# A change to a kernel

A Trainium2 kernel in raw Bass. Each change is traced through the code before it is run; then its result is given, and at the end why.

## The inputs

From the reference program:

~~~python
kernel_name = 'mk_xattn_ffn_d1_seqx_r4_8e1ab7'
~~~

The reference program's inputs, by name, type and shape:

~~~text
x: float32 [64, 256, 256]
ctx_1024: float32 [64, 120, 256]
L0_xattn_Wq: float32 [256, 256]
L0_xattn_bq: float32 [256]
L0_xattn_Wk: float32 [256, 256]
L0_xattn_bk: float32 [256]
L0_xattn_Wv: float32 [256, 256]
L0_xattn_bv: float32 [256]
L0_xattn_ln_gamma: float32 [256]
L0_xattn_ln_beta: float32 [256]
L0_ffn_gate_w: float32 [16, 256]
L0_ffn_expert_w: float32 [16, 256, 256]
L0_ffn_expert_b: float32 [16, 256]
~~~

## The kernel

This version passes the check below. Parts that the changes do not touch are left out, as marked.

~~~python
from contextlib import ExitStack
import concourse.bass as bass
from concourse import mybir
F32 = mybir.dt.float32
F32R = mybir.dt.float32r
BF16 = mybir.dt.bfloat16
I32 = mybir.dt.int32
U32 = mybir.dt.uint32
ALU = mybir.AluOpType
ACT = mybir.ActivationFunctionType
AX_X = mybir.AxisListType.X
P = 128
NB, S, D = 64, 256, 256
SC = 120
NH = 16
E = 16
NT = S // P
KC = D // P
TOK = NB * S
SCALE = (D // NH) ** -0.5
EPS = 1e-5
W0_COL, W1_COL, S_COL, ID_COL, POS_COL, RANK_COL, E0_COL, E1_COL = range(D, D + 8)
ROW = D + 8
FULL = D + ROW
# ... lines 25 to 28 left out
ROWS = SPARE + E * P
PAD_ID = TOK
OUT_ROWS = TOK + 2 * E * P
DUMP = TILES * P
LEAD, FILLS, FACTS = 12, 48, 8
V = 16
PAIRS = V // 2
# ... lines 36 to 42 stand in the diff
class Batch:
    def __init__(self, c):
        self.c = c
    def __sub__(self, n):
        return Batch(self.c - n)
    def __add__(self, n):
        return Batch(self.c + n)
    def exists(self):
        return 0 <= self.c < NB
    def times(self, k, plus=0):
# ... lines 53 to 57 left out
def settle(eng, passed):
    eng.sem_inc(passed, 1)
def dense_steps(step, low, high):
    for s in range(low, high):
        step(Batch(s))
def expert_bodies(eng, body, k, peel_first=0, peel_last=0):
    for i in range(peel_first):
        body(k, i)
    with eng.Fori(peel_first, TRIPS - peel_last) as i:
        body(k, i)
    for i in range(TRIPS - peel_last, TRIPS):
        body(k, i)
def pair_number(k, i, j):
    return i * PAIRS + (k * TRIPS * PAIRS + j)
def slot_uses(k, i, j, each, plus=0):
# ... lines 73 to 78 stand in the diff
        half = int(isinstance(i, int) and i * V >= P)
        row = (column * 2 + k) * 2 + half
        low = V - count if count > V // 2 else 0
        eng.load(regs[low:low + count], table[row:row + 1, bass.ds(i * V - half * P + low, count)])
        return [nc.snap(r, min_val=0, max_val=max_val) for r in regs[low:low + count]]
    return read
def build(nc, x, ctx_t, wkv_t, wq_t, gate_t, we_t, bkv, be, bq, gamma, beta, out):
    bins = [nc.dram_tensor("bins0", [ROWS, ROW], F32, kind="Internal").ap(),
            nc.dram_tensor("bins1", [DUMP + 2 * E * P, FULL], F32, kind="Internal").ap()]
# ... lines 88 to 90 left out
    with ExitStack() as ctx:
# ... lines 92 to 95 left out
        def sem(name):
            return ctx.enter_context(nc.semaphore(name))
        ident = sb("ident", [P, P])
        ones_row = sb("ones_row", [1, P])
        ones_bf = sb("ones_bf", [P, P], BF16)
        minus_ones = sb("minus_ones", [P, P])
        before = sb("before", [P, P], BF16)
        not_before = sb("not_before", [P, P], BF16)
        head_mask = sb("head_mask", [P, KC, P])
        iota_e = sb("iota_e", [P, E])
        id_step = sb("id_step", [P, NT], I32)
# ... lines 107 to 116 left out
        we_head = sb("we_head", [P, KC, E * D], F32R)
        we_rest = we[:].bitcast(F32R)
        we_sum = sb("we_sum", [P, 2, E * D // WE_PIECES])
        idle = sb("idle", [P, 2 * D], BF16)
# ... lines 121 to 158 left out
        cnt_i = sb("cnt_i", [P, 2, E], I32)
        tiles_i = sb("tiles_i", [P, 2, E], I32)
# ... lines 161 to 167 left out
        table = sb("table", [8, P], I32)
        base1 = sb("base1", [P, E])
        marks = sb("marks", [P, 2, 4, E])
        base_of = sb("base_of", [P, 4])
        row_in = sb("row_in", [P, V, FULL])
        row_flat = row_in[:].rearrange("p v r -> p (v r)")
        wkv = row_flat[:, 0:4 * D].rearrange("p (c n) -> p c n", c=KC)
        be_rows = row_flat[:, 4 * D:4 * D + E * D // 2].bitcast(BF16)
        put_at = sb("put_at", [P, V], I32)
        row_head = sb("row_head", [P, RB, 2, KC, P], F32R)
        row_rest = sb("row_rest", [P, RB, 2, KC, P], F32R)
        y = xh[:].rearrange("p a t d -> p (a t) d")[:, 0:V]
        ps_ht = ps("ps_ht", [P, KC, NT, P])
        ps_kv = ps("ps_kv", [P, 2 * D])
        ps_q = [ps(f"ps_q{n}", [P, 512]) for n in range(KC)]
        ps_mg = ps("ps_mg", [P, 512])
        ps_att = ps("ps_att", [P, NT, D])
        ps_h2t = ps("ps_h2t", [P, KC, NT, P])
        ps_rank = ps("ps_rank", [P, 512])
        ktv = ps_mg[:, 0:D]
        logits = ps_mg[:, D:D + NT * E].rearrange("p (t e) -> p t e", e=E)
        rank = ps_rank[:, 0:NT * 2 * E].rearrange("p (t c e) -> p t c e", t=NT, e=E)
# ... lines 190 to 195 stand in the diff
        s_whead = sem("weight_heads_ready")
        s_wrest = sem("weight_rests_ready")
        s_whalf = sem("weight_halves_added")
        s_wsum = sem("weight_column_sums_ready")
        s_fold = sem("weights_with_bias_ready")
        s_gsum = sem("gate_column_sums_ready")
# ... lines 202 to 205 left out
        s_passed = sem("passed_by_pool")
# ... lines 207 to 254 left out
        s_prk = sem("ranks_ready")
        s_pick = sem("rank_picked")
        s_pos = sem("positions_ready")
        s_end = sem("rank_ends_ready")
        s_tab = sem("table_step")
        s_found = sem("table_columns_ready")
# ... lines 261 to 266 stand in the diff
        s_py = sem("pair_multiplied")
        s_y = sem("pair_result_ready")
        s_loc = sem("second_position_step")
        s_part = [sem(f"partial_sums_loaded{n}") for n in range(PAIRS)]
        s_sum2 = sem("pair_rows_summed")
        s_put = [sem(f"pair_rows_put{n}") for n in range(PAIRS)]
# ... lines 273 to 277 left out
        def piece(n):
            return slice(n * E * D // WE_PIECES, (n + 1) * E * D // WE_PIECES)
        block = ctx.enter_context(nc.Block())
        @block.sync
        def _(sp):
            def load(b):
                n = b.buf(4)
                if b.c >= 4:
                    sp.wait_ge(s_xb, (b - 4).times(1, 1))
                    sp.wait_ge(s_h, (b - 4).times(1, 1))
                    sp.wait_ge(s_crest, (b - 4).times(1, 1))
                sp.dma_start(x_sb[:, n], batch_of(x_v, b)).then_inc(s_x[n], 16)
                sp.dma_start(c_sb[:, n], batch_of(ctx_t, b)).then_inc(s_c[n], 16)
            load(Batch(0))
            sp.dma_start(kv_bias[:], bkv.partition_broadcast(SC)).then_inc(s_w[1], 16)
            sp.dma_start(be_in[:], be.rearrange("(p n) -> p n", p=P)).then_inc(s_be_in, 16)
            sp.dma_start(wkv, wkv_t.rearrange("(c p) n -> p c n", p=P)).then_inc(s_w[0], 16)
            sp.dma_start(wq[:], wq_t.rearrange("(c p) n -> p c n", p=P)).then_inc(s_w[2], 16)
            sp.dma_start(bq_sb[:], bq).then_inc(s_w[2], 16)
            sp.dma_start(beta_sb[:], beta.partition_broadcast(P)).then_inc(s_w[3], 16)
            sp.dma_start(gamma_sb[:], gamma.partition_broadcast(P)).then_inc(s_w[3], 16)
            sp.dma_start(wg[:], gate_t.rearrange("(c p) n -> p c n", p=P)).then_inc(s_w[3], 16)
            load(Batch(1))
            load(Batch(2))
            sp.wait_ge(s_split, 5)
            sp.dma_start(parts_as_rows(be_dram), be_part[:]).then_inc(s_ebd, 16)
            load(Batch(3))
            sp.wait_ge(s_zero, 3)
            sp.wait_ge(s_ebd, 16)
            sp.dma_start(be_rows[0:65:32, :], be_dram).then_inc(s_eb, 16)
            def prepare_experts(step):
                for n in pieces(step, 4):
                    sp.dma_start(we[:, :, piece(n)],
                                 we_t.rearrange("(c p) n -> p c n", p=P)[:, :, piece(n)]
                                 ).then_inc(s_we[n], 16)
                if step >= LEAD - 4:
                    sp.wait_ge(s_const, 2)
                    q = step - (LEAD - 4)
                    spare = bins[0][SPARE + 4 * q * P:SPARE + 4 * (q + 1) * P, :].rearrange("(j p) d -> p j d", p=P)
                    sp.dma_start(spare[:, :, 0:D], zeros[:, 0:D].unsqueeze(1).to_broadcast([P, 4, D])
                                 ).then_inc(s_init, 16)
                    sp.dma_start(spare[:, :, D:ROW], pad_facts[:, 1, 4 * q:4 * q + 4, :]).then_inc(s_init, 16)
                if step == LEAD - 5:
                    sp.wait_ge(s_const, 2)
                    regions = bins[0][0:SPARE, :].rearrange("(r n) d -> n r d", n=REGION)
                    facts = pad_facts[:, 0].rearrange("p (r o) d -> p r o d", o=2)
                    for o, ends in enumerate((regions[0:PAD], regions[REGION - PAD:REGION])):
                        sp.dma_start(ends[:, :, 0:D], zeros[:, 0:D].unsqueeze(1).to_broadcast([P, E // 2, D])
                                     ).then_inc(s_init, 16)
                        sp.dma_start(ends[:, :, D:ROW], facts[:, :, o, :]).then_inc(s_init, 16)
            facts_of_all = pad_facts[:].rearrange("p a e d -> p (a e) d")
            def fill_second(n):
                j = n % FACTS
                rows1 = bins[1][n * FILL * P:(n + 1) * FILL * P, :].rearrange("(n p) d -> p n d", p=P)
                sp.dma_start(rows1[:, :, 0:2 * D], zeros[:].unsqueeze(1).to_broadcast([P, FILL, 2 * D])
                             ).then_inc(s_prefill, 16)
                sp.dma_start(rows1[:, :, 2 * D:FULL], facts_of_all[:, j * FILL:(j + 1) * FILL, :]
# ... lines 335 to 341 left out
                if LEAD <= s.c < LEAD + FILLS:
                    fill_second(s.c - LEAD)
            dense_steps(step, 0, NB)
            for n in range(4):
                sp.wait_ge(s_row[n], 32 * (NB // 4))
            sp.wait_ge(s_init, 2 * 16 * (E // 4 + 2))
# ... lines 348 to 377 stand in the diff
                        load_part(j, 0, FULL, s_in[j])
            expert_bodies(sp, load_first, 0, peel_first=1, peel_last=1)
            expert_bodies(sp, load_second, 1, peel_first=1)
            for j in range(PAIRS):
                sp.wait_ge(s_put[j], put_count(2, 0, j))
        @block.gpsimd
        def _(pool):
            steps = [0]
            def done(ins):
# ... lines 387 to 389 left out
            done(pool.memset(ident[:], 0.0))
            done(pool.affine_select(out=ident[:], in_=ident[:], compare_op=ALU.not_equal, fill=1.0, base=0,
                                    pattern=[[-1, P]], channel_multiplier=1))
            done(pool.memset(ones_bf[:], 1.0))
            done(pool.memset(ones_row[:], 1.0))
            done(pool.memset(minus_ones[:], -1.0))
            done(pool.affine_select(out=before[:], in_=ones_bf[:], compare_op=ALU.is_gt, fill=0.0, base=0,
                                    pattern=[[1, P]], channel_multiplier=-1))
            done(pool.affine_select(out=not_before[:], in_=ones_bf[:], compare_op=ALU.is_ge, fill=0.0, base=0,
# ... lines 399 to 401 left out
            done(pool.memset(head_mask[:], SCALE))
            done(pool.affine_select(out=mask, in_=mask, compare_op=ALU.is_ge, fill=0.0, base=0,
                                    pattern=[[0, KC], [-G, P // G], [0, G]], channel_multiplier=1))
            done(pool.affine_select(out=mask, in_=mask, compare_op=ALU.is_ge, fill=0.0, base=G - 1,
                                    pattern=[[0, KC], [G, P // G], [0, G]], channel_multiplier=-1))
            done(pool.iota(iota_e[:], [[1, E]], base=0, channel_multiplier=0,
                           allow_small_or_imprecise_dtypes=True))
            done(pool.iota(tile_no[:], [[P, 2]], base=0, channel_multiplier=1,
                           allow_small_or_imprecise_dtypes=True))
            done(pool.memset(bin_base[:], 0.0))
            base = bin_base[:].rearrange("p t c (r o) -> p t c r o", o=2)
            for t in range(NT):
                done(pool.iota(base[:, t, 0, :, 0], [[REGION, E // 2]], base=PAD, channel_multiplier=0,
# ... lines 415 to 424 left out
            def make_pads():
# ... lines 426 to 429 left out
                number = pad_facts[:].bitcast(I32)
# ... lines 431 to 433 left out
            def context_rest(b):
# ... lines 435 to 437 left out
                pool.tensor_tensor(c_rest[:, b.buf(2)], c_sb[:, b.buf(4)],
                                   c_head[:, b.buf(2)].bitcast(F32),
                                   ALU.subtract).then_inc(s_crest, 1)
            context_rest(Batch(0))
            def step(s):
# ... lines 443 to 447 left out
                if s.exists():
                    n = s.buf(2)
                    pool.wait_ge(s_x[s.buf(4)], s.uses(4, 16))
                    pool.tensor_tensor(x_beta[:, n], x_sb[:, s.buf(4)],
                                       beta_sb[:].unsqueeze(1).to_broadcast([P, NT, D]),
                                       ALU.add).then_inc(s_xb, 1)
                if s.c == 0:
                    make_pads()
                if s.c >= 1:
                    for n in pieces(s.c - 1, 1):
# ... lines 458 to 460 left out
                        pool.tensor_tensor(we_sum[:, n % 2], we[:, 0, piece(n)], we[:, 1, piece(n)],
                                           ALU.add).then_inc(s_whalf, 1)
                if s.c >= 4:
                    for n in pieces(s.c - 4, 1):
                        pool.wait_ge(s_whead, n + 1)
                        pool.tensor_tensor(we_rest[:, :, piece(n)], we[:, :, piece(n)],
                                           we_head[:, :, piece(n)].bitcast(F32),
                                           ALU.subtract).then_inc(s_wrest, 1)
                f = s - 3
                if f.exists():
                    r = rows[:, f.buf(4)]
                    if f.c >= 4:
                        pool.wait_ge(s_row[f.buf(4)], (f - 4).uses(4, 32))
                        ids = r[:, :, ID_COL].bitcast(I32)
                        pool.tensor_tensor(ids, ids, id_step[:], ALU.add).then_inc(s_id, 1)
                    pool.wait_ge(s_topi, f.times(1, 1))
                    pool.tensor_copy(r[:, :, E1_COL], top_i[:, f.buf(2), :, 1]).then_inc(s_e1, 1)
                    if f.c < NB - 1:
                        pool.wait_ge(s_w0, f.times(1, 1))
                        pool.tensor_tensor(r[:, :, W1_COL], r[:, :, W0_COL], exps[:, :, E + 1], ALU.mult).then_inc(s_w1, 1)
# ... lines 481 to 485 left out
                    for t in range(NT):
                        pool.indirect_dma_start(
                            out=bins[0], in_=r[:, t, :],
                            out_offset=bass.IndirectOffsetOnAxis(
                                ap=r[:, t, POS_COL:POS_COL + 1].bitcast(I32), axis=0),
                            in_offset=None).then_inc(s_row[f.buf(4)], 16)
            dense_steps(step, 0, NB + 3)
# ... lines 493 to 508 stand in the diff
            pe.matmul(ps_rank[:, 0:NT * 2 * E], ones_row[:], bin_base[0:1].rearrange("o t c e -> o (t c e)"),
                      start=True, stop=False, skip_group_check=True).then_inc(s_rank0, 1)
            def project_kv(s):
                pe.wait_ge(s_crest, s.times(1, 1))
                if s.c >= 1:
                    pe.wait_ge(s_kv, (s - 1).times(1, 1))
                elif s.c == 0:
                    pe.wait_ge(s_wkvr, 1)
                for c in range(KC):
                    head, rest = c_head[:, s.buf(2), c, :], c_rest[:, s.buf(2), c, :]
                    pe.matmul(ps_kv[0:SC, :], head, wkv_head[:, c, :], start=(c == 0), stop=False)
                    pe.matmul(ps_kv[0:SC, :], head, wkv_rest[:, c, :], start=False, stop=False)
                    mm = pe.matmul(ps_kv[0:SC, :], rest, wkv_head[:, c, :], start=False, stop=(c == KC - 1))
                mm.then_inc(s_pkv, 1)
            def attend(b):
# ... lines 524 to 527 left out
                for t in range(NT):
                    for c in range(KC):
                        mm = pe.matmul(ps_att[:, t, c * P:(c + 1) * P], q_t[:, c, t, :], kvm[:, c, :],
                                       start=True, stop=True)
                mm.then_inc(s_patt, 1)
            def transpose_h(b):
# ... lines 534 to 540 left out
                for c in range(KC):
                    for t in range(NT):
                        mm = pe.transpose(ps_ht[:, c, t, :], h[:, b.buf(4), t, c * P:(c + 1) * P], ident[:])
                mm.then_inc(s_pht, 1)
            def multiply_ktv(b):
# ... lines 546 to 548 left out
                for c in range(KC):
                    mm = pe.matmul(ktv[:, c * P:(c + 1) * P], kv[:, 0, c * P:(c + 1) * P],
                                   kv[:, 1, c * P:(c + 1) * P], start=True, stop=True)
                mm.then_inc(s_pm, 1)
            def project_q(b, dc):
# ... lines 554 to 559 left out
                for c in range(KC):
                    mm = pe.matmul(ps_q[dc][:, 0:S], wq[:, c, dc * P:(dc + 1) * P], h_t[:, c, :, :],
                                   start=(c == 0), stop=(c == KC - 1))
                mm.then_inc(s_pq, 1)
            def transpose_h2(b):
# ... lines 565 to 567 left out
                for c in range(KC):
                    for t in range(NT):
                        mm = pe.transpose(ps_h2t[:, c, t, :], rows[:, b.buf(4), t, c * P:(c + 1) * P], ident[:])
                mm.then_inc(s_ph2t, 1)
            def gate(b):
                pe.wait_ge(s_h2t, b.times(1, 1))
                pe.wait_ge(s_m, (b + 2).times(1, 1) if (b + 2).exists() else NB)
                if b.c >= NB - 2:
# ... lines 576 to 578 left out
                for t in range(NT):
                    for c in range(KC):
                        mm = pe.matmul(logits[:, t, :], h2_t[:, c, t, :], wg_centred[:, c, :],
                                       start=(c == 0), stop=(c == KC - 1))
                mm.then_inc(s_pg, 1)
# ... lines 584 to 586 left out
            def close_ranks(b):
                pe.wait_ge(s_pick, b.times(1, 1))
                counted(0, not_before, b, 0)
                counted(0, ones_bf, b, 1)
                return counted(1, not_before, b, 1)
            def rank_tokens(b):
# ... lines 593 to 596 left out
                counted(1, ones_bf, b, 0)
                counted(1, before, b, 1).then_inc(s_prk, 1)
            def sum_gate_columns(b):
                pe.wait_ge(s_w[3], 48)
                pe.wait_ge(s_ht, b.times(1, 1))
                for c in range(KC):
                    mm = pe.matmul(ps_fold[:, 0:E], minus_ones[:], wg[:, c, :], start=(c == 0), stop=(c == KC - 1))
                mm.then_inc(s_gsum, 1)
            def sum_columns(n, b):
                pe.wait_ge(s_whalf, n + 1)
                pe.wait_ge(s_ht, b.times(1, 1))
                if n == 0:
# ... lines 609 to 617 stand in the diff
                    project_q(s, 0)
                if (s - 3).exists():
# ... lines 620 to 625 stand in the diff
                if s.c == 1:
                    sum_gate_columns(s)
                if s.c >= 2:
                    for n in pieces(s.c - 2, 1):
                        sum_columns(n, s)
                if (s - 2).exists():
# ... lines 632 to 675 stand in the diff
            for k in range(2):
# ... lines 677 to 684 stand in the diff
            act.add_instruction(mybir.InstLoadActFuncSet(name=nc.get_next_instruction_name(),
                                                         act_func_set_id=LOG_EXP_SET, ins=[], outs=[]))
            act.wait_ge(s_zero, 1)
            def context_head(b):
                act.wait_ge(s_c[b.buf(4)], b.uses(4, 16))
                if b.c >= 2:
                    act.wait_ge(s_pkv, (b - 2).times(1, 1))
                act.activation(c_head[:, b.buf(2)], c_sb[:, b.buf(4)], ACT.Copy).then_inc(s_chead, 1)
            context_head(Batch(0))
            act.wait_ge(s_w[0], 16)
            act.activation(wkv_head[:], wkv, ACT.Copy).then_inc(s_wkvh, 1)
            def inverse_root(n, b):
                act.wait_ge(s_mv[n], b.times(1, 1))
                act.activation(lnv[:, n, :], st[:, n, b.buf(2), :, 2], ACT.Ln, bias=eps[:, 0:1],
                               scale=1.0 / D).then_inc(s_ln[n], 1)
                act.wait_ge(s_ln[n], b.times(1, 1))
                if n == 2:
                    act.activation(sigma[:], lnv[:, n, :], ACT.Exp, scale=0.5)
                act.activation(rstd[:, n, b.buf(2), :], lnv[:, n, :], ACT.Exp, scale=-0.5).then_inc(s_rstd[n], 1)
            def copy_q(b, dc):
# ... lines 705 to 709 left out
                act.activation(q_t[:, dc, :, :].rearrange("p t n -> p (t n)"), ps_q[dc][:, 0:S], ACT.Identity,
# ... lines 711 to 716 left out
            def shift_of_x1(b):
# ... lines 718 to 720 left out
                for t in range(NT):
                    a = act.activation(rows[:, b.buf(4), t, S_COL:S_COL + 1], st[:, 2, b.buf(2), t, 1:2], ACT.Identity,
# ... lines 723 to 739 left out
            def copy_h_t(b):
# ... lines 741 to 743 left out
                act.activation(h_t[:], ps_ht[:], ACT.Copy).then_inc(s_ht, 1)
            def copy_h2_t(b):
# ... lines 746 to 748 left out
                act.activation(h2_t[:], ps_h2t[:], ACT.Copy).then_inc(s_h2t, 1)
            def step(s):
# ... lines 751 to 773 left out
                for n in pieces(s.c - 3, 1):
                    act.wait_ge(s_fold, n + 1)
                    act.activation(we_head[:, :, piece(n)], we[:, :, piece(n)], ACT.Copy).then_inc(s_whead, 1)
            dense_steps(step, -1, NB + 3)
            def head_rows(k, i, j):
                number = pair_number(k, i, j)
                act.wait_ge(s_prt, number + 1)
# ... lines 781 to 803 stand in the diff
                    weigh(k, TRIPS - 1, j)
        @block.vector
        def _(dve):
            dve.memset(eps[:], EPS).then_inc(s_zero, 1)
            dve.memset(idle[:].bitcast(U32), 0).then_inc(s_zero, 1)
            dve.memset(be_rows.bitcast(U32), 0).then_inc(s_zero, 1)
            def split(src, rest, part, n):
                dve.tensor_copy(part[:, 0, :], src).then_inc(s_split, 1)
                dve.wait_ge(s_split, n + 1)
                dve.tensor_tensor(rest[:, 0, :], src, part[:, 0, :], ALU.subtract).then_inc(s_split, 1)
# ... lines 814 to 816 left out
                dve.tensor_tensor(rest[:, 1, :], rest[:, 0, :], part[:, 1, :], ALU.subtract).then_inc(s_split, 1)
# ... lines 818 to 822 left out
            def mean_shift(n, b):
                dve.wait_ge(s_rstd[n], b.times(1, 1))
                dve.scalar_tensor_tensor(out=nmr[:], in0=st[:, n, b.buf(2), :, 1], scalar=-1.0,
                                         in1=rstd[:, n, b.buf(2), :], op0=ALU.mult, op1=ALU.mult).then_inc(s_nmr[n], 1)
            def copy_scores(b):
# ... lines 828 to 830 left out
                dve.tensor_tensor(scores, logits, rstd[:, 2, b.buf(2), :].unsqueeze(2).to_broadcast([P, NT, E]),
                                  ALU.mult).then_inc(s_sc, 1)
# ... lines 833 to 836 left out
            def score_gaps(b):
                dve.wait_ge(s_top, b.times(1, 1))
                dve.tensor_tensor(gaps[:], scores_top[:, :, 0:E + 2], top[:, :, 0:1].to_broadcast([P, NT, E + 2]),
                                  ALU.subtract).then_inc(s_gap, 1)
# ... lines 841 to 846 left out
            def mark_experts(b):
                dve.wait_ge(s_topi, b.times(1, 1))
                dve.tensor_tensor(onehot[:, b.buf(2)], iota_e[:].unsqueeze(1).unsqueeze(1).to_broadcast([P, NT, 2, E]),
                                  top_i[:, b.buf(2), :, 0:2].unsqueeze(3).to_broadcast([P, NT, 2, E]),
                                  ALU.is_equal).then_inc(s_oh, 1)
            def sum_exps(b):
                dve.wait_ge(s_exp, b.times(1, 1))
                dve.tensor_reduce(sums[:], exps[:, :, 0:E], AX_X, ALU.add).then_inc(s_sums, 1)
# ... lines 855 to 857 left out
            def first_weights(b):
                dve.wait_ge(s_inv, b.times(1, 1))
                dve.tensor_tensor(rows[:, b.buf(4), :, W0_COL], inverse[:], rstd[:, 2, b.buf(2), :],
                                  ALU.mult).then_inc(s_w0, 1)
            def second_weights(b):
                dve.wait_ge(s_w0, b.times(1, 1))
                r = rows[:, b.buf(4)]
                dve.tensor_tensor(r[:, :, W1_COL], r[:, :, W0_COL], exps[:, :, E + 1], ALU.mult).then_inc(s_w1, 1)
            def pick_ranks(b):
                dve.wait_ge(s_prk, b.times(1, 1))
                dve.tensor_tensor(picked[:], rank.rearrange("p t c e -> p (t c) e"),
                                  onehot[:, b.buf(2)].rearrange("p t c e -> p (t c) e"),
                                  ALU.mult).then_inc(s_pick, 1)
# ... lines 871 to 878 left out
            def add_attention(b):
                dve.wait_ge(s_patt, b.times(1, 1))
                dve.wait_ge(s_h, b.times(1, 1))
                dve.tensor_tensor(att[:], ps_att[:], h[:, b.buf(4)], ALU.add).then_inc(s_att, 1)
            def add_kv_bias(b):
# ... lines 884 to 886 left out
                dve.tensor_tensor(kv[:].rearrange("p a d -> p (a d)"), ps_kv[0:SC, :], kv_bias[:],
                                  ALU.add).then_inc(s_kv, 1)
            def mask_ktv(b):
# ... lines 890 to 892 left out
                dve.tensor_tensor(kvm[:].rearrange("p c n -> p (c n)"), ktv,
                                  head_mask[:].rearrange("p c n -> p (c n)"), ALU.mult).then_inc(s_m, 1)
            def scale(b):
# ... lines 896 to 901 left out
            def finish_x1(b):
# ... lines 903 to 907 left out
                for t in range(NT):
                    dve.scalar_tensor_tensor(out=x1[:, b.buf(2), t, :], in0=scaled[:, t, :],
                                             scalar=rstd[:, 1, b.buf(2), t:t + 1],
                                             in1=x_beta[:, b.buf(2), t, :], op0=ALU.mult,
                                             op1=ALU.add).then_inc(s_x1, 1)
            def centre_gate():
                dve.wait_ge(s_gsum, 1)
                dve.scalar_tensor_tensor(out=wg_centred[:], in0=ps_fold[:, 0:E].unsqueeze(1).to_broadcast([P, KC, E]),
                                         scalar=1.0 / D, in1=wg[:], op0=ALU.mult, op1=ALU.add).then_inc(s_gfold, 1)
            def fold_bias(n):
                dve.wait_ge(s_wsum, n + 1)
                part = we[:, :, piece(n)]
                dve.scalar_tensor_tensor(out=part, in0=ps_fold.unsqueeze(1).to_broadcast([P, KC, 2 * D]),
                                         scalar=1.0 / D, in1=part, op0=ALU.mult, op1=ALU.add).then_inc(s_fold, 1)
            def step(s):
                p, b, f, nxt = s - 1, s - 2, s - 3, s + 1
                if s.c == 0:
                    dve.wait_ge(s_wkvh, 1)
                    dve.tensor_tensor(wkv_rest[:], wkv, wkv_head[:].bitcast(F32), ALU.subtract).then_inc(s_wkvr, 1)
# ... lines 927 to 982 left out
            def done(*ins):
# ... lines 984 to 989 left out
            done(dve.tensor_tensor(cnt_i[:], totals, base_less[:], ALU.subtract))
            done(dve.tensor_scalar(tiles_i[:], cnt_i[:], P.bit_length() - 1, None, ALU.logical_shift_right))
            done(dve.tensor_copy(tiles_f[:], tiles_i[:]), dve.tensor_copy(runs[:, 0], tiles_i[:]))
# ... lines 993 to 995 left out
            dve.tensor_scalar(sh[:, :, :, 1], ends[:, :, :, 1], -1.0, 1.0, ALU.mult, ALU.add)
            for k in range(2):
                dve.scalar_tensor_tensor(out=sh[:, k, :, 0], in0=tp[:, k, :, 0], scalar=-float(P),
                                         in1=ends[:, k, :, 0], op0=ALU.mult, op1=ALU.add)
            a, d = 0, 1
            while d < E:
                done(dve.tensor_tensor(runs[:, 1 - a], runs[:, a], scan[:, a, :, E // 2 - d:E // 2 + E - d], ALU.add))
                a, d = 1 - a, 2 * d
            upto, before_e = runs[:, a], runs[:, 1 - a]
            done(dve.tensor_scalar(shift[:, :, E], upto[:, :, E - 1], -float(P), float(SPARE), ALU.mult, ALU.add),
                 dve.tensor_tensor(before_e, upto, tiles_f[:], ALU.subtract))
            done(dve.scalar_tensor_tensor(out=shift[:, :, 0:E], in0=before_e, scalar=-float(P),
                                          in1=shift[:, :, 0:E], op0=ALU.mult, op1=ALU.add),
                 dve.tensor_tensor(reached[:], tile_no[:].unsqueeze(1).unsqueeze(3).to_broadcast([P, 2, 2, E]),
                                   upto.unsqueeze(2).to_broadcast([P, 2, 2, E]), ALU.is_ge))
            done(dve.tensor_tensor(delta[:], shift[:, :, 1:E + 1], shift[:, :, 0:E], ALU.subtract),
                 dve.tensor_reduce(found[:, 1], reached[:], AX_X, ALU.add))
            done(dve.tensor_tensor(reached_d[:], reached[:],
                                   delta[:].unsqueeze(2).to_broadcast([P, 2, 2, E]), ALU.mult))
            done(dve.tensor_reduce(found[:, 0], reached_d[:], AX_X, ALU.add))
            done(dve.tensor_tensor(found[:, 0], found[:, 0],
                                   shift[:, :, 0:1].to_broadcast([P, 2, 2]), ALU.add))
            dve.scalar_tensor_tensor(out=found[:, 0], in0=tile_no[:].unsqueeze(1).to_broadcast([P, 2, 2]),
                                     scalar=float(P), in1=found[:, 0], op0=ALU.mult, op1=ALU.add)
            dve.tensor_scalar(found[:, 1], found[:, 1], float(E - 1), float(D), ALU.min,
                              ALU.mult).then_inc(s_found, 1)
            done(dve.tensor_scalar(base1[:], before_e[:, 1], float(P), None, ALU.mult))
            dve.wait_ge(s_tt, 1)
            dve.tensor_copy(table[:], ps_kv[0:8, 0:P]).then_inc(s_table, 1)
            def rest_rows(k, i, j):
# ... lines 1026 to 1073 stand in the diff
                    sum_rows(k, TRIPS - 1, j)
def kernel(**inputs):
    import numpy as np
    import concourse.bacc as bacc
    from concourse.bass_utils import run_bass_kernel_spmd
    g = {n.replace("L0_xattn_", "").replace("L0_ffn_", ""): np.asarray(v) for n, v in inputs.items()}
    c = np.ascontiguousarray
    arrays = {
        "x": c(g["x"].reshape(TOK, D)),
        "ctx_t": c(g["ctx_1024"].transpose(0, 2, 1).reshape(NB, KC, P, SC).transpose(0, 2, 1, 3)),
# ... lines 1084 to 1099 left out
    return r.results[0]["out_rows"][0:TOK].reshape(NB, S, D)
~~~

## The check

Each version is built for the chip and then run in the instruction-level simulator with its race detector on. The run must end, and the outputs must be finite and agree with the reference within bounds. A version can fail by a data race, a semaphore race, a deadlock, NaN or inf, wrong values, a read of memory that it has not written, or a refusal by the build. The simulator fills memory that was never written with NaN and refuses most reads of bytes that still belong to an earlier tile.

## Change 1, to the kernel above

~~~diff
--- before.py
+++ after.py
@@ -36,7 +36,7 @@
 FILL = TILES // FILLS
 TRIPS = TILES // V
 FULL_TILES = TOK // P + E - 1
-WARM_TABLE, WARM_LOADS, WARM_BOUNDARY = 16, 20, 36
+WARM_ATTEND, WARM_H2, WARM_GATE, WARM_TABLE, WARM_LOADS, WARM_BOUNDARY, WARM_ROWS = 7, 4, 6, 17, 18, 36, 4
 WE_PIECES = 8
 RB = 4
 LOG_EXP_SET = 6
@@ -73,6 +73,8 @@
     return i * each + each * (k * TRIPS + j // PAIRS + plus)
 def put_count(k, i, j):
     return slot_uses(k, i, j, 32) - k * 16 * (TILES - FULL_TILES) * (j % PAIRS == PAIRS - 1)
+def first_trip(i):
+    return isinstance(i, int) and i == 0
 def table_reader(nc, eng, table, column, max_val):
     regs = [eng.alloc_register(f"column{column}_{n}") for n in range(V)]
     def read(k, i, count=V):
@@ -190,6 +192,7 @@
         ps_rt = [ps_ht, ps_h2t] + [b[:].rearrange("p (t c n) -> p t c n", t=2, c=KC) for b in (ps_mg, ps_rank)]
         ps_y = [ps_att] + [b[:].rearrange("p (t d) -> p t d", t=2) for b in (ps_q[1], ps_kv, ps_q[0])]
         YB = len(ps_y)
+        first_rt, first_y = [ps_rt[0], ps_rt[2]], [ps_y[0], ps_y[2]]
         ps_fold = ps_ht[:].rearrange("p c t n -> p (c t n)")
         s_w = [sem(f"weights{n}_loaded") for n in range(4)]
         s_we = [sem(f"expert_weights_loaded{n}") for n in range(WE_PIECES)]
@@ -261,6 +264,14 @@
         s_tt = sem("table_transposed")
         s_table = sem("table_placed")
         s_in = [sem(f"row_pair_loaded{n}") for n in range(PAIRS)]
+        s_in0 = sem("first_row_tile_loaded")
+        s_prt0 = sem("first_row_tile_transposed")
+        s_rhead0 = sem("first_row_tile_head_ready")
+        s_rt0 = sem("first_row_tile_copied")
+        s_py0 = sem("first_tile_multiplied")
+        s_y0 = sem("first_tile_result_ready")
+        s_loc0 = sem("first_second_position_step")
+        s_sum0 = sem("first_tile_rows_summed")
         s_prt = sem("row_pair_transposed")
         s_rhead = sem("row_heads_ready")
         s_rt = sem("row_pair_copied")
@@ -348,30 +359,29 @@
             sp.wait_ge(s_table, 1)
             first_rows = table_reader(nc, sp, table, 0, ROWS - P)
             def load_first(k, i):
-                first_trip = isinstance(i, int) and i == 0
-                firsts = first_rows(k, i, V // 4 if first_trip else V)
+                firsts = first_rows(k, i, V // 4 if first_trip(i) else V)
                 for j in range(PAIRS):
-                    if not first_trip:
+                    if not first_trip(i):
                         sp.wait_ge(s_put[j], put_count(k, i, j))
                     elif 2 * j == V // 4:
                         firsts += first_rows(k, i, V - V // 4)
                     for t in range(2):
-                        sp.dma_start(row_in[:, 2 * j + t, D:FULL],
-                                     bins[k][bass.ds(firsts[2 * j + t], P), :]).then_inc(s_in[j], 16)
+                        sp.dma_start(row_in[:, 2 * j + t, D:FULL], bins[k][bass.ds(firsts[2 * j + t], P), :]
+                                     ).then_inc(s_in0 if first_trip(i) and j + t == 0 else s_in[j], 16)
             def load_second(k, i):
                 def load_part(j, low, high, landed):
                     for t in range(2 * j, 2 * j + 2):
-                        sp.dma_start(row_in[:, t, low:high],
-                                     bins[k][bass.ds(i * (V * P) + t * P, P), low:high]).then_inc(landed, 16)
+                        first = first_trip(i) and t == 0 and landed is s_in[0]
+                        sp.dma_start(row_in[:, t, low:high], bins[k][bass.ds(i * (V * P) + t * P, P), low:high]
+                                     ).then_inc(s_in0 if first else landed, 16)
                 if isinstance(i, int) and i == 0:
                     for j in range(PAIRS):
                         sp.wait_ge(s_put[j], put_count(1, 0, j))
-                    for half in range(2):
-                        pairs = range(half * PAIRS // 2, (half + 1) * PAIRS // 2)
-                        for j in pairs:
-                            load_part(j, D, FULL, s_in[j])
-                        for j in pairs:
-                            load_part(j, 0, D, s_part[j])
+                    load_part(0, D, FULL, s_in[0])
+                    for j in range(1, PAIRS):
+                        load_part(j, D, FULL, s_in[j])
+                        load_part(j - 1, 0, D, s_part[j - 1])
+                    load_part(PAIRS - 1, 0, D, s_part[PAIRS - 1])
                 else:
                     for j in range(PAIRS):
                         sp.wait_ge(s_sum2, pair_number(k, i, j) - PAIRS + 1)
@@ -493,16 +503,21 @@
             pool.wait_ge(s_prefill, 2 * 16 * FILLS)
             def put(k, i):
                 for j in range(PAIRS):
-                    pool.wait_ge(s_sum2, pair_number(k, i, j) + 1)
-                    settle(pool, s_passed)
+                    first = first_trip(i) and j == 0
+                    if not first:
+                        pool.wait_ge(s_sum2, pair_number(k, i, j) + 1)
+                        settle(pool, s_passed)
                     last = isinstance(i, int) and i == TRIPS - 1
                     for t in range(2 * j, min(2 * j + 2, FULL_TILES - i * V) if last else 2 * j + 2):
+                        if first:
+                            pool.wait_ge(s_sum2 if t else s_sum0, pair_number(k, i, j) + 1 if t else k + 1)
+                            settle(pool, s_passed)
                         pool.indirect_dma_start(
                             out=bins[1] if k == 0 else out, in_=row_in[:, t, :] if k == 0 else y[:, t, :],
                             out_offset=bass.IndirectOffsetOnAxis(ap=put_at[:, t:t + 1], axis=0),
                             in_offset=None).then_inc(s_put[j], 16)
-            expert_bodies(pool, put, 0, peel_last=1)
-            expert_bodies(pool, put, 1, peel_last=1)
+            expert_bodies(pool, put, 0, peel_first=1, peel_last=1)
+            expert_bodies(pool, put, 1, peel_first=1, peel_last=1)
         @block.tensor
         def _(pe):
             pe.wait_ge(s_const, 1)
@@ -609,9 +624,15 @@
                     pe.wait_ge(s_eb, 16)
                 pe.matmul(ps_fold, ones_bf[:], be_rows[:, piece(n)], start=True, stop=False)
                 pe.matmul(ps_fold, minus_ones[:], we_sum[:, n % 2], start=False, stop=True).then_inc(s_wsum, 1)
+            def keep_warm(bank, times):
+                for _ in range(times):
+                    pe.matmul(bank[:, 0:2 * D], ones_bf[:], idle[:], start=True, stop=True)
             def step(s):
+                draining = s.c >= NB
                 if (s - 1).exists():
                     attend(s - 1)
+                if draining:
+                    keep_warm(ps_kv, WARM_ATTEND if s.c == NB else WARM_GATE)
                 if s.exists():
                     transpose_h(s)
                     project_kv(s)
@@ -620,6 +641,8 @@
                     rank_tokens(s - 3)
                 if (s - 2).exists():
                     transpose_h2(s - 2)
+                    if draining:
+                        keep_warm(ps_kv, WARM_H2)
                 if s.exists():
                     multiply_ktv(s)
                     project_q(s, 1)
@@ -632,44 +655,58 @@
                     gate(s - 2)
             dense_steps(step, 0, NB + 3)
             close_ranks(Batch(NB - 1)).then_inc(s_end, 1)
-            def keep_warm(bank, times):
-                for _ in range(times):
-                    pe.matmul(bank[:, 0:2 * D], ones_bf[:], idle[:], start=True, stop=True)
             keep_warm(ps_q[0], WARM_TABLE)
             pe.wait_ge(s_found, 1)
             pe.transpose(ps_kv[0:8, 0:P], found[:].rearrange("p q c h -> p (q c h)"), ident[:]).then_inc(s_tt, 1)
             keep_warm(ps_q[0], WARM_LOADS)
+            def transpose_tile(j, t, bank):
+                for c in range(KC):
+                    at = D + c * P
+                    mm = pe.transpose(bank[:, t, c, :],
+                                      row_in[:, 2 * (j % PAIRS) + t, at:at + P], ident[:])
+                return mm
+            def loads(k, i, j):
+                return slot_uses(k, i, j, 32, 1) - 16 * (k + 1) * (j % PAIRS == 0)
             def transpose_rows(k, i, j):
-                pe.wait_ge(s_in[j % PAIRS], slot_uses(k, i, j, 32, 1))
-                for t in range(2):
-                    for c in range(KC):
-                        at = D + c * P
-                        mm = pe.transpose(ps_rt[j % RB][:, t, c, :],
-                                          row_in[:, 2 * (j % PAIRS) + t, at:at + P], ident[:])
-                mm.then_inc(s_prt, 1)
+                pe.wait_ge(s_in[j % PAIRS], loads(k, i, j))
+                transpose_tile(j, 0, ps_rt[j % RB])
+                transpose_tile(j, 1, ps_rt[j % RB]).then_inc(s_prt, 1)
             pe.wait_ge(s_table, 1)
             offsets = table_reader(nc, pe, table, 1, (E - 1) * D)
+            def products_tile(j, t, at, bank):
+                o = bank[:, t, :]
+                for c in range(KC):
+                    heads, rests = row_head[:, j % RB, t, c, :], row_rest[:, j % RB, t, c, :]
+                    w_head = we_head[:, c, bass.ds(at[2 * j + t], D)]
+                    pe.matmul(o, heads, w_head, start=(c == 0), stop=False)
+                    pe.matmul(o, rests, w_head, start=False, stop=False)
+                    mm = pe.matmul(o, heads, we_rest[:, c, bass.ds(at[2 * j + t], D)], start=False,
+                                   stop=(c == KC - 1))
+                return mm
             def products(k, i, j, at):
-                number = pair_number(k, i, j)
-                pe.wait_ge(s_rt, number + 1)
-                for t in range(2):
-                    o = ps_y[j % YB][:, t, :]
-                    for c in range(KC):
-                        heads, rests = row_head[:, j % RB, t, c, :], row_rest[:, j % RB, t, c, :]
-                        w_head = we_head[:, c, bass.ds(at[2 * j + t], D)]
-                        pe.matmul(o, heads, w_head, start=(c == 0), stop=False)
-                        pe.matmul(o, rests, w_head, start=False, stop=False)
-                        mm = pe.matmul(o, heads, we_rest[:, c, bass.ds(at[2 * j + t], D)], start=False,
-                                       stop=(c == KC - 1))
-                mm.then_inc(s_py, 1)
+                pe.wait_ge(s_rt, pair_number(k, i, j) + 1)
+                products_tile(j, 0, at, ps_y[j % YB])
+                products_tile(j, 1, at, ps_y[j % YB]).then_inc(s_py, 1)
+            def first_pair(k, at, bank):
+                pe.wait_ge(s_in0, 16 * (k + 1))
+                transpose_tile(0, 0, first_rt[0]).then_inc(s_prt0, 1)
+                pe.wait_ge(s_in[0], loads(k, 0, 0))
+                transpose_tile(0, 1, first_rt[1]).then_inc(s_prt, 1)
+                keep_warm(bank, WARM_ROWS)
+                pe.wait_ge(s_rt0, k + 1)
+                products_tile(0, 0, at, first_y[0]).then_inc(s_py0, 1)
+                transpose_rows(k, 0, 1)
+                pe.wait_ge(s_rt, pair_number(k, 0, 0) + 1)
+                products_tile(0, 1, at, first_y[1]).then_inc(s_py, 1)
             def multiply(k, i):
-                at = first_at if isinstance(i, int) and i == 0 else offsets(k, i)
+                at = first_at if first_trip(i) else offsets(k, i)
                 for j in range(PAIRS):
-                    starting = isinstance(i, int) and i == 0 and j < 2
+                    starting = first_trip(i) and j < 2
                     ending = isinstance(i, int) and i == TRIPS - 1 and j >= PAIRS - 2
                     if not starting and not ending:
                         transpose_rows(k, i, j + 2)
-                    products(k, i, j, at)
+                    if not (first_trip(i) and j == 0):
+                        products(k, i, j, at)
                     if starting:
                         transpose_rows(k, i, j + 2)
             pe.wait_ge(s_wrest, WE_PIECES)
@@ -677,8 +714,7 @@
                 if k == 1:
                     keep_warm(ps_rank, WARM_BOUNDARY)
                 first_at = offsets(k, 0)
-                for j in range(2):
-                    transpose_rows(k, 0, j)
+                first_pair(k, first_at, (ps_q[0], ps_rank)[k])
                 expert_bodies(pe, multiply, k, peel_first=1, peel_last=1)
         @block.scalar
         def _(act):
@@ -781,23 +817,35 @@
                 if not (isinstance(number, int) and number < RB):
                     act.wait_ge(s_py, number + 1 - RB)
                 act.activation(row_head[:, j % RB], ps_rt[j % RB][:], ACT.Copy).then_inc(s_rhead, 1)
+            def weigh_tile(k, j, t, bank):
+                out_of, w = bank[:, t, :], D + (W0_COL, W1_COL)[k]
+                return act.activation(out_of, out_of, ACT.Relu, scale=row_in[:, 2 * (j % PAIRS) + t, w:w + 1])
             def weigh(k, i, j):
-                number = pair_number(k, i, j)
+                act.wait_ge(s_py, pair_number(k, i, j) + 1)
+                weigh_tile(k, j, 0, ps_y[j % YB])
+                weigh_tile(k, j, 1, ps_y[j % YB]).then_inc(s_y, 1)
+            def first_pairs(k):
+                number = pair_number(k, 0, 0)
+                act.wait_ge(s_prt0, k + 1)
+                if k == 1:
+                    act.wait_ge(s_py, number + 1 - RB)
+                act.activation(row_head[:, 0, 0], first_rt[0][:, 0], ACT.Copy).then_inc(s_rhead0, 1)
+                act.wait_ge(s_prt, number + 1)
+                act.activation(row_head[:, 0, 1], first_rt[1][:, 1], ACT.Copy).then_inc(s_rhead, 1)
+                act.wait_ge(s_py0, k + 1)
+                weigh_tile(k, 0, 0, first_y[0]).then_inc(s_y0, 1)
+                head_rows(k, 0, 1)
                 act.wait_ge(s_py, number + 1)
-                out_of = ps_y[j % YB]
-                j = j % PAIRS
-                for t in range(2):
-                    w = D + (W0_COL, W1_COL)[k]
-                    a = act.activation(out_of[:, t, :], out_of[:, t, :], ACT.Relu, scale=row_in[:, 2 * j + t, w:w + 1])
-                a.then_inc(s_y, 1)
+                weigh_tile(k, 0, 1, first_y[1]).then_inc(s_y, 1)
+                head_rows(k, 0, 2)
+                weigh(k, 0, 1)
+                head_rows(k, 0, 3)
             def choice(k, i):
-                for j in range(PAIRS):
-                    starting = isinstance(i, int) and i == 0 and j < 4
-                    if starting and j >= 2:
-                        weigh(k, i, j - 2)
+                if first_trip(i):
+                    first_pairs(k)
+                for j in range(4 if first_trip(i) else 0, PAIRS):
                     head_rows(k, i, j)
-                    if not starting:
-                        weigh(k, i, j - 2)
+                    weigh(k, i, j - 2)
             for k in range(2):
                 expert_bodies(act, choice, k, peel_first=2)
                 for j in range(PAIRS - 2, PAIRS):
@@ -1026,48 +1074,78 @@
                 dve.wait_ge(s_rhead, pair_number(k, i, j) + 1)
                 dve.tensor_tensor(row_rest[:, j % RB], ps_rt[j % RB][:], row_head[:, j % RB].bitcast(F32),
                                   ALU.subtract).then_inc(s_rt, 1)
-            def locate(i, j):
-                tiles = slice(2 * j, 2 * j + 4)
-                at = i * (3 * PAIRS // 2) + 3 * j // 2
+            def locate(tiles, done, at):
+                many = tiles.stop - tiles.start
                 facts = row_in[:, tiles, D:FULL]
-                dve.tensor_tensor(marks[:, 0], iota_e[:].unsqueeze(1).to_broadcast([P, 4, E]),
-                                  facts[:, :, E1_COL:E1_COL + 1].to_broadcast([P, 4, E]), ALU.is_equal).then_inc(s_loc, 1)
-                dve.wait_ge(s_loc, at + 1)
-                dve.tensor_tensor(marks[:, 1], marks[:, 0], base1[:].unsqueeze(1).to_broadcast([P, 4, E]),
-                                  ALU.mult).then_inc(s_loc, 1)
-                dve.wait_ge(s_loc, at + 2)
-                dve.tensor_reduce(base_of[:], marks[:, 1], AX_X, ALU.add).then_inc(s_loc, 1)
-                dve.wait_ge(s_loc, at + 3)
-                dve.tensor_tensor(put_at[:, tiles], base_of[:], facts[:, :, RANK_COL].bitcast(I32), ALU.add)
+                here, worth = marks[:, 0, 0:many], marks[:, 1, 0:many]
+                dve.tensor_tensor(here, iota_e[:].unsqueeze(1).to_broadcast([P, many, E]),
+                                  facts[:, :, E1_COL:E1_COL + 1].to_broadcast([P, many, E]), ALU.is_equal).then_inc(done, 1)
+                dve.wait_ge(done, at + 1)
+                dve.tensor_tensor(worth, here, base1[:].unsqueeze(1).to_broadcast([P, many, E]),
+                                  ALU.mult).then_inc(done, 1)
+                dve.wait_ge(done, at + 2)
+                dve.tensor_reduce(base_of[:, 0:many], worth, AX_X, ALU.add).then_inc(done, 1)
+                dve.wait_ge(done, at + 3)
+                dve.tensor_tensor(put_at[:, tiles], base_of[:, 0:many], facts[:, :, RANK_COL].bitcast(I32), ALU.add)
+            def sum_tile(j, t, bank):
+                slot = 2 * (j % PAIRS) + t
+                return dve.scalar_tensor_tensor(out=row_in[:, slot, 0:D], in0=row_in[:, slot, D:2 * D],
+                                                scalar=row_in[:, slot, D + S_COL:D + S_COL + 1],
+                                                in1=bank[:, t, :], op0=ALU.subtract, op1=ALU.add)
+            def place_pair(j):
+                pair = slice(2 * j, 2 * j + 2)
+                dve.tensor_copy(put_at[:, pair], row_in[:, pair, D + ID_COL].bitcast(I32))
             def sum_rows(k, i, j):
                 number = pair_number(k, i, j)
                 dve.wait_ge(s_y, number + 1)
-                if k == 1:
+                if k == 0:
+                    sum_tile(j, 0, ps_y[j % YB])
+                    at = sum_tile(j, 1, ps_y[j % YB])
+                else:
                     dve.wait_ge(s_part[j % PAIRS], 32)
                     if not (isinstance(number, int) and number < (TRIPS + 1) * PAIRS):
                         dve.wait_ge(s_put[j % PAIRS], put_count(k, i, j))
-                out_of = ps_y[j % YB]
-                j = j % PAIRS
-                pair = slice(2 * j, 2 * j + 2)
-                if k == 0:
-                    for n, t in enumerate(range(2 * j, 2 * j + 2)):
-                        at = dve.scalar_tensor_tensor(out=row_in[:, t, 0:D], in0=row_in[:, t, D:2 * D],
-                                                      scalar=row_in[:, t, D + S_COL:D + S_COL + 1],
-                                                      in1=out_of[:, n, :], op0=ALU.subtract, op1=ALU.add)
-                else:
-                    dve.tensor_copy(put_at[:, pair], row_in[:, pair, D + ID_COL].bitcast(I32))
+                    out_of = ps_y[j % YB]
+                    j = j % PAIRS
+                    pair = slice(2 * j, 2 * j + 2)
+                    place_pair(j)
                     at = dve.tensor_tensor(y[:, pair], out_of[:], row_in[:, pair, 0:D], ALU.add)
                 at.then_inc(s_sum2, 1)
+            def first_pairs(k):
+                number = pair_number(k, 0, 0)
+                def sum_one(t):
+                    if k == 0:
+                        return sum_tile(0, t, first_y[t])
+                    return dve.tensor_tensor(y[:, t], first_y[t][:, t, :], row_in[:, t, 0:D], ALU.add)
+                for t, (headed, rested, count) in enumerate(((s_rhead0, s_rt0, k + 1), (s_rhead, s_rt, number + 1))):
+                    dve.wait_ge(headed, count)
+                    dve.tensor_tensor(row_rest[:, 0, t], first_rt[t][:, t], row_head[:, 0, t].bitcast(F32),
+                                      ALU.subtract).then_inc(rested, 1)
+                if k == 0:
+                    locate(slice(0, 2), s_loc0, 0)
+                else:
+                    dve.wait_ge(s_part[0], 32)
+                    place_pair(0)
+                dve.wait_ge(s_y0, k + 1)
+                sum_one(0).then_inc(s_sum0, 1)
+                rest_rows(k, 0, 1)
+                dve.wait_ge(s_y, number + 1)
+                sum_one(1).then_inc(s_sum2, 1)
+                if k == 0:
+                    locate(slice(2, 4), s_loc0, 3)
+                rest_rows(k, 0, 2)
+                sum_rows(k, 0, 1)
+                rest_rows(k, 0, 3)
+                if k == 0:
+                    locate(slice(4, 8), s_loc, 0)
             def choice(k, i):
-                for j in range(PAIRS):
-                    starting = isinstance(i, int) and i == 0 and j < 4
-                    if starting and j >= 2:
-                        sum_rows(k, i, j - 2)
+                if first_trip(i):
+                    first_pairs(k)
+                for j in range(4 if first_trip(i) else 0, PAIRS):
                     rest_rows(k, i, j)
                     if k == 0 and j % 2 == 1:
-                        locate(i, j - 1)
-                    if not starting:
-                        sum_rows(k, i, j - 2)
+                        locate(slice(2 * j - 2, 2 * j + 2), s_loc, i * (3 * PAIRS // 2) + 3 * (j // 2) - 3)
+                    sum_rows(k, i, j - 2)
             for k in range(2):
                 expert_bodies(dve, choice, k, peel_first=1)
                 for j in range(PAIRS - 2, PAIRS):
~~~

### Trace

1. Hunks in order.
 - Constants: seven WARM counts.
 - `first_trip(i)` helper.
 - `first_rt = [ps_rt[0], ps_rt[2]]` is ps_ht and ps_mg; `first_y = [ps_y[0], ps_y[2]]` is ps_att and ps_kv.
 - Eight semaphores: s_in0, s_prt0, s_rhead0, s_rt0, s_py0, s_y0, s_loc0, s_sum0.
 - SP: tile 0 of each pass raises s_in0; the first loads of pass 1 are reordered.
 - Pool: trip 0 is peeled and pair 0 is put tile by tile.
 - PE: warm matmuls into ps_kv in the last dense steps; `first_pair`, `loads`, split helpers.
 - ACT and DVE: `first_pairs`; `locate` takes a slice, a semaphore and a base.

2. Warm matmuls in draining steps. Could they overwrite ps_kv before DVE has read it? The first runs at s.c = 64, after `project_kv(63)`. The reader is add_kv_bias(63), raising s_kv. `multiply_ktv(63)` ran at step 63 and reads kv, which that instruction writes; its waits are left out. `attend(63)` before the warm reads kvm, which derives from it. A PE dependence on that chain is needed for the passing results too, but the printed lines only imply it. Nothing else uses ps_kv until the table transpose, also on PE. The operand `idle` is zeroed at the head of DVE's queue, and `ones_bf` is already read by `sum_columns`. The shape is 512 fp32, one bank.

3. Load counts. s_in0 gets 16 in pass 0 and 16 in pass 1; PE waits for `16 * (k + 1)`. For s_in[0]: pass 0 trip 0 gives 16, and `loads(0,0,0)` = 32 − 16 = 16. Trip i: 16 + 32i; the formula gives 32i + 32 − 16. The end of pass 0 is 32·TRIPS − 16. Pass 1 trip 0 adds 16 for tile 1: 32·TRIPS; the formula gives 32(TRIPS+1) − 32. The call with j = 8 has j%8 = 0 and j//8 = 1, so it gets the same subtraction. Counts agree, and each wait asks for everything issued on that semaphore. A DMA finishes its 16 parts separately, but SP issues the next trip's load only after s_put or s_sum2, which follow PE's earlier wait.
 In `load_second` the test `landed is s_in[0]` picks only the facts-and-data part of tile 0; the s_part[0] loads still add 32, which DVE awaits.

4. Transposes of pair 0. Tile 0 goes to ps_ht[:,0], tile 1 to ps_mg[:,1]. Is ps_mg free this early in pass 0? Its last dense reader is `copy_scores(63)`, whose result leads to the top experts, one-hot, ranks and `pick_ranks(63)`; `close_ranks` waits for s_pick, and PE has also waited for s_found. Free. In pass 1, ps_ht and ps_mg were last used by pairs 4 and 6 of the last trip; PE's `products` for those waited for s_rt, raised after DVE's final read.

5. Bank collisions at the start. ACT copies ps_ht while PE writes ps_mg; DVE subtracts from ps_ht only after s_rhead0, which ACT raises when done there; DVE reads ps_mg after s_rhead. The warm bank is ps_q[0] in pass 0 (no reader left) and ps_rank in pass 1 (pair 7's s_rt already awaited). Later, `transpose_rows(k,0,2)` into ps_mg comes after PE's `wait_ge(s_rt, number + 1)`, raised by the tile 1 subtraction; pair 4 into ps_ht likewise follows. No two engines meet in a bank.

6. Products. Tile 0 into ps_att[:,0], tile 1 into ps_kv[:,1]. In pass 1 their last readers are sum_rows of pass 0, pairs 4 and 6. DVE issues all of these, the two trailing `sum_rows(k, TRIPS - 1, j)` included, before it raises s_rt0 to 2; DVE is a strict FIFO, so that raise follows the reads. In pass 0 ps_kv's last reader is the table copy raising s_table, awaited by PE. Next, could products of pair 2 overwrite ps_kv before tile 1 is summed? They wait for s_rt = number+3, raised by `rest_rows(k,0,2)`, which stands after `sum_one(1)`. Pair 4's products into ps_att wait on a still later rest. Accumulation groups run one after another, each opened by `start=(c == 0)`.

7. Deadlock, by hand.
 - PE: T0a, T0b, warm, P0a (s_rt0), T1, P0b (s_rt n+1), T2, P1, T3, T4, P2.
 - ACT: H0a, H0b, W0a (s_py0), H1, W0b, H2, W1, H3, H4, W2.
 - DVE: R0a, R0b, locate, S0a (s_y0), R1, S0b, R2, S1, R3, locate, R4, S2.
 H1 needs T1, which needs only P0a. R1 needs H1. P1 needs R1 and T2 needs nothing of it. W1 needs P1; H3 needs T3 after P1; S1 needs W1. All advance. Pool's tile 0 wait on s_sum0 and tile 1 on s_sum2 follow S0a and S0b. SP's pass 1 load needs s_put[0], which still gains 32 in trip 0.

8. Overwritten row_head and row_rest in pass 1: ACT waits `s_py` to number + 1 − 4, so the previous user of slot 0 is done; DVE follows through s_rhead0. In pass 0 the slot is fresh. Pair 1's head writes slot 1 under its own wait.

9. locate counts. s_loc0: bases 0 and 3. s_loc: tiles 4–7 base 0; j=5 gives 0+6−3 = 3; j=7 gives 6; total 9. Trip 1, j=1: 12−3 = 9; j=3: 12; j=5: 15; j=7: 18; trip 2 starts at 21, formula 24−3. The seeming mismatch with 12 per trip is just the three moved increments. Shapes: many is 2 or 4, and marks and base_of are cut to it. base_of is rewritten only behind the next locate's `dve.wait_ge(done, at + 1)`, whose increment comes from an instruction issued after put_at has read it.
 Each put_at slice is written before the sum that releases it: tiles 0–1 before S0a, 2–3 before sum_rows(1), 4–7 before sum_rows(2) at j=4, 8–11 before sum_rows(4).

10. Pass 1 of pair 0: `place_pair(0)` overwrites put_at[:,0:2]. Could a last pass 0 put still read them? SP waited for every s_put before the loads that DVE's s_part[0] wait requires. `sum_one` writes y before its first put, reads one PSUM operand, and row_in[:, t, 0:D] is covered by that same wait. Trip 1's load over slot 0 waits s_sum2, which S0b raises after S0a on the same queue.

11. Operands. Activation reads [P, KC, P] from one bank into row_head[:,0,t], equal shapes; `bank[:, t, :]` is legal on both ps_att and the rearranged ps_kv view. Eight more semaphores against the hardware's 256; the full tally is not printed. s_passed has one more increment, and no printed line waits on it.

12. Weighing: no fault was found. The riskiest new access is the split first pair reusing ps_kv and ps_mg; it is closed by `sum_one(1)` preceding `rest_rows(k, 0, 2)` and by `pe.wait_ge(s_rt, pair_number(k, 0, 0) + 1)`. What remains open is the left-out waits of `multiply_ktv` and `attend`, ahead of the ps_kv warm matmuls. The forecast is a pass.

Verdict before the run: it passes the check (chance of passing: 84 in 100).

### Result

The version passed the check. It also gave the right result on a Trainium2 chip.

## Why change 1 passed

A near version failed with a data race:

~~~text
PsumBankConflict: PSUM bank conflict (core 0): Activation READ(ps_ht) and the earlier PE WRITE(ps_ht) both use PSUM bank 0, partitions 0-31, and nothing orders them: the earlier instruction is PE instruction #2262 and engine Activation is only synchronized with PE instructions through #2260.
Prior Instruction I-6577 :  PE Matmult out=[dt.float32@ps_ht_set+384:[[512, 128], [1, 128]]] in=[dt.float32@ident_set:[[128, 128], [1, 128]], dt.float32@row_in_set+904:[[8320, 128], [1, 128]]] start_tensor_calc=True stop_tensor_calc=True is_transpose=True tile_size=(128, 128) tile_position=(0, 0)  update:S[row_pair_transposed]++1
[cut]
~~~

From that version to this one (the hunks that bear on the fault; 4 others are left out):

~~~diff
--- before.py
+++ after.py
@@ -193,4 +193,5 @@
         ps_y = [ps_att] + [b[:].rearrange("p (t d) -> p t d", t=2) for b in (ps_q[1], ps_kv, ps_q[0])]
         YB = len(ps_y)
+        first_rt, first_y = [ps_rt[0], ps_rt[2]], [ps_y[0], ps_y[2]]
         ps_fold = ps_ht[:].rearrange("p c t n -> p (c t n)")
         s_w = [sem(f"weights{n}_loaded") for n in range(4)]
@@ -659,8 +660,8 @@
             pe.transpose(ps_kv[0:8, 0:P], found[:].rearrange("p q c h -> p (q c h)"), ident[:]).then_inc(s_tt, 1)
             keep_warm(ps_q[0], WARM_LOADS)
-            def transpose_tile(j, t):
+            def transpose_tile(j, t, bank):
                 for c in range(KC):
                     at = D + c * P
-                    mm = pe.transpose(ps_rt[j % RB][:, t, c, :],
+                    mm = pe.transpose(bank[:, t, c, :],
                                       row_in[:, 2 * (j % PAIRS) + t, at:at + P], ident[:])
                 return mm
@@ -685,17 +686,17 @@
             def products(k, i, j, at):
                 pe.wait_ge(s_rt, pair_number(k, i, j) + 1)
-                products_tile(j, 0, at)
-                products_tile(j, 1, at).then_inc(s_py, 1)
+                products_tile(j, 0, at, ps_y[j % YB])
+                products_tile(j, 1, at, ps_y[j % YB]).then_inc(s_py, 1)
             def first_pair(k, at, bank):
                 pe.wait_ge(s_in0, 16 * (k + 1))
-                transpose_tile(0, 0).then_inc(s_prt0, 1)
+                transpose_tile(0, 0, first_rt[0]).then_inc(s_prt0, 1)
                 pe.wait_ge(s_in[0], loads(k, 0, 0))
-                transpose_tile(0, 1).then_inc(s_prt, 1)
+                transpose_tile(0, 1, first_rt[1]).then_inc(s_prt, 1)
                 keep_warm(bank, WARM_ROWS)
                 pe.wait_ge(s_rt0, k + 1)
-                products_tile(0, 0, at).then_inc(s_py0, 1)
+                products_tile(0, 0, at, first_y[0]).then_inc(s_py0, 1)
                 transpose_rows(k, 0, 1)
                 pe.wait_ge(s_rt, pair_number(k, 0, 0) + 1)
-                products_tile(0, 1, at).then_inc(s_py, 1)
+                products_tile(0, 1, at, first_y[1]).then_inc(s_py, 1)
             def multiply(k, i):
                 at = first_at if first_trip(i) else offsets(k, i)
@@ -829,12 +830,12 @@
                 if k == 1:
                     act.wait_ge(s_py, number + 1 - RB)
-                act.activation(row_head[:, 0, 0], ps_rt[0][:, 0], ACT.Copy).then_inc(s_rhead0, 1)
+                act.activation(row_head[:, 0, 0], first_rt[0][:, 0], ACT.Copy).then_inc(s_rhead0, 1)
                 act.wait_ge(s_prt, number + 1)
-                act.activation(row_head[:, 0, 1], ps_rt[0][:, 1], ACT.Copy).then_inc(s_rhead, 1)
+                act.activation(row_head[:, 0, 1], first_rt[1][:, 1], ACT.Copy).then_inc(s_rhead, 1)
                 act.wait_ge(s_py0, k + 1)
-                weigh_tile(k, 0, 0).then_inc(s_y0, 1)
+                weigh_tile(k, 0, 0, first_y[0]).then_inc(s_y0, 1)
                 head_rows(k, 0, 1)
                 act.wait_ge(s_py, number + 1)
-                weigh_tile(k, 0, 1).then_inc(s_y, 1)
+                weigh_tile(k, 0, 1, first_y[1]).then_inc(s_y, 1)
                 head_rows(k, 0, 2)
                 weigh(k, 0, 1)
@@ -1115,9 +1116,9 @@
                 def sum_one(t):
                     if k == 0:
-                        return sum_tile(k, 0, t)
-                    return dve.tensor_tensor(y[:, t], ps_y[0][:, t, :], row_in[:, t, 0:D], ALU.add)
+                        return sum_tile(0, t, first_y[t])
+                    return dve.tensor_tensor(y[:, t], first_y[t][:, t, :], row_in[:, t, 0:D], ALU.add)
                 for t, (headed, rested, count) in enumerate(((s_rhead0, s_rt0, k + 1), (s_rhead, s_rt, number + 1))):
                     dve.wait_ge(headed, count)
-                    dve.tensor_tensor(row_rest[:, 0, t], ps_rt[0][:, t], row_head[:, 0, t].bitcast(F32),
+                    dve.tensor_tensor(row_rest[:, 0, t], first_rt[t][:, t], row_head[:, 0, t].bitcast(F32),
                                       ALU.subtract).then_inc(rested, 1)
                 if k == 0:
~~~

The break was easiest in the first row pair, where tile 1's transposes may now run while ScalarE is still copying tile 0. `first_rt = [ps_rt[0], ps_rt[2]]` keeps them apart: tile 0 goes to ps_ht, tile 1 to ps_mg.

The near version put both tiles into `ps_rt[0]`. Its message names a TensorE transpose into ps_ht+384, from row_in+904, raising `row_pair_transposed`. With FULL = 520, 904 = 520 + 256 + 128, so it is tile 1, c = 1. ScalarE was synchronized only through #2260, likely tile 0's transpose that raises `s_prt0`. The ScalarE read is likely the copy into `row_head[:, 0, 0]`, which waits for nothing later. Different columns do not help. The message treats bank 0, partitions 0-31 as one resource, and the PSUM page of the Trainium skill agrees: two engines in one bank and quadrant collide, whichever bytes they touch.

`transpose_rows` was safe because ScalarE waited for both tiles through `s_prt`. `first_y` separates ps_att from ps_kv likewise: ScalarE weighs tile 0 while TensorE may multiply tile 1. The old shared result bank would likely have collided too (not run). Reuse is closed by `pe.wait_ge(s_rt, pair_number(k, 0, 0) + 1)` before pair 2 enters ps_mg, and by `sum_one(1)` standing before `rest_rows(k, 0, 2)`.

The trace in hindsight. Step 5 decided it: "ACT copies ps_ht while PE writes ps_mg" is the separation that the near version lacked, and step 6 covers the result banks. Step 11 is false in "s_passed has one more increment": pair 0 of trip 0 settles twice instead of once in each of two passes, so there are two more in all. Nothing printed waits on that count. Step 7's VectorE list leaves out `locate(slice(2, 4), s_loc0, 3)`, which pass 0 runs between S0b and R2; it waits only on counts that VectorE itself raises, so the deadlock argument stands. Step 2 rested on the left-out waits of `multiply_ktv` and `attend`; step 4's dense-phase readers partly did too. The pass settles step 2's doubt for the simulator, and the matching chip result is one correct run. The recounted load and `s_loc` counts hold.

To carry over. When one wait for a pair is split into a wait per tile, check that the tile being read by ScalarE or VectorE and the tile TensorE writes next lie in different PSUM banks; disjoint columns of one bank are not enough.
